# A change to a kernel

A Trainium2 kernel in raw Bass. Each change is traced through the code before it is run; then its result is given, and at the end why.

## The inputs

From the reference program:

~~~python
kernel_name = 'mk_hybrid_d1_jaxref_r4_621779'
_drawn_inputs = setup_inputs
def setup_inputs(seed: int=0):
    np.random.seed(seed)
    _w = jnp.asarray
    def _L0_attn_a_setup():
        import jax, jax.numpy as jnp
        import numpy as np
        NUM_HEADS = 16
        HIDDEN = 256
        HEAD_DIM = HIDDEN // NUM_HEADS
        GROUP_SIZE = 64
        def _attention(q, k, v, head_dim):
            scores = jnp.einsum('bghqd,bghkd->bghqk', q, k) / head_dim ** 0.5
            w = jax.nn.softmax(scores, axis=-1)
            return jnp.einsum('bghqk,bghkd->bghqd', w, v)
        key = jax.random.key(seed)
        k1, k2, k3 = jax.random.split(key, 3)
        hidden_states = jax.random.normal(k1, (2, 2048, HIDDEN), dtype=jnp.float32)
        w_qkv = jax.random.normal(k2, (3 * HIDDEN, HIDDEN), dtype=jnp.float32) * 0.02
        b_qkv = jax.random.normal(k3, (3 * HIDDEN,), dtype=jnp.float32) * 0.02
        return {'hidden_states': hidden_states, 'w_qkv': w_qkv, 'b_qkv': b_qkv}
    _L0_attn_a_in = _L0_attn_a_setup()
    def _L0_attn_b_setup():
        import jax, jax.numpy as jnp
        import numpy as np
        HIDDEN = 256
        HEADS = 16
        BATCH = 2
        SEQ = 512
        key = jax.random.key(seed)
        k1, k2, k3 = jax.random.split(key, 3)
        x = jax.random.normal(k1, (BATCH, SEQ, HIDDEN), dtype=jnp.float32)
        w_qkv = jax.random.normal(k2, (3 * HIDDEN, HIDDEN), dtype=jnp.float32)
        w_o = jax.random.normal(k3, (HIDDEN, HIDDEN), dtype=jnp.float32)
        return {'x': x, 'w_qkv': w_qkv, 'w_o': w_o}
    _L0_attn_b_in = _L0_attn_b_setup()
    def _L0_ffn_setup():
        import jax, jax.numpy as jnp
        import numpy as np
        key = jax.random.key(seed)
        k1, k2, k3, k4 = jax.random.split(key, 4)
        B, T, M = (4, 512, 256)
        E, F = (16, 1024)
        x = jax.random.normal(k1, (B, T, M), dtype=jnp.float32) * 0.02
        Wg = jax.random.normal(k2, (M, E), dtype=jnp.float32) * 0.02
        w1 = jax.random.normal(k3, (E, M, F), dtype=jnp.float32) * 0.02
        w2 = jax.random.normal(k4, (E, F, M), dtype=jnp.float32) * 0.02
        return {'x': x, 'Wg': Wg, 'w1': w1, 'w2': w2}
    _L0_ffn_in = _L0_ffn_setup()
    _d = {'L0_attn_a_hidden_states': _L0_attn_a_in['hidden_states'], 'L0_attn_a_w_qkv': _L0_attn_a_in['w_qkv'], 'L0_attn_a_b_qkv': _L0_attn_a_in['b_qkv'], 'L0_attn_b_w_qkv': _L0_attn_b_in['w_qkv'], 'L0_attn_b_w_o': _L0_attn_b_in['w_o'], 'L0_ffn_Wg': _L0_ffn_in['Wg'], 'L0_ffn_w1': _L0_ffn_in['w1'], 'L0_ffn_w2': _L0_ffn_in['w2']}
    _x0 = _d['L0_attn_a_hidden_states']
    _d['L0_attn_a_hidden_states'] = jax.random.normal(jax.random.fold_in(jax.random.key(seed), 1), (16, 1024, 256), dtype=_x0.dtype)
    del _x0
    return _d
def setup_inputs(seed=0):
    import zlib
    import numpy as np
    out = dict(_drawn_inputs(seed))
    spreads = {}
    factors = {}
    for name, (base, spread) in spreads.items():
        noise = np.random.default_rng([zlib.crc32(name.encode()), seed]).standard_normal(out[name].shape)
        drawn = base * np.exp(spread * noise) if base else spread * noise
        out[name] = jnp.asarray(drawn.astype(out[name].dtype))
    for name, factor in factors.items():
        out[name] = (out[name] * factor).astype(out[name].dtype)
    return out
~~~

## The kernel

This version passes the check below. Parts that the changes do not touch are left out, as marked.

~~~python
from contextlib import ExitStack
import concourse.bass as bass
from concourse import mybir
ALU = mybir.AluOpType
ACT = mybir.ActivationFunctionType
AX_X = mybir.AxisListType.X
F32 = mybir.dt.float32
F32R = mybir.dt.float32r
BF16 = mybir.dt.bfloat16
U32 = mybir.dt.uint32
EPS = 1e-5
def tools(nc, ctx, stage):
    own = []
    def sb(name, shape, dt):
        return ctx.enter_context(nc.sbuf_tensor(f"{stage}_{name}", shape, dt))
    def ps(name, shape):
        return ctx.enter_context(nc.psum_tensor(f"{stage}_{name}", shape, F32))
    def sem(name):
        own.append(nc.alloc_semaphore(f"{stage}_{name}"))
        return own[-1]
# ... lines 21 to 25 left out
def row(view, g):
    if isinstance(g, int):
        return view[g]
    letters = "a b c d e"[:2 * (len(view.shape) - 1) - 1]
    return view[bass.ds(g, 1)].rearrange(f"o {letters} -> (o {letters[0]}){letters[1:]}")
def after(eng, sem, value):
    if isinstance(value, int) and value <= 0:
        return
    eng.wait_ge(sem, value)
def groups(eng, n, body, apart=1):
# ... lines 36 to 45 left out
    def __init__(self, eng, sem, per, before=0):
        self.eng, self.sem, self.per, self.before, self.n = eng, sem, per, before, 0
# ... lines 48 to 56 left out
def three_pass(nc, out, operands, start=True, stop=True, **kw):
    last = None
    products = [p for a_hi, a_lo, b_hi, b_lo in operands for p in ((a_hi, b_hi), (a_hi, b_lo), (a_lo, b_hi))]
    for n, (a, b) in enumerate(products):
        last = nc.tensor.matmul(out, a, b, start=start and n == 0, stop=stop and n == len(products) - 1, **kw)
    return last
class Shared:
    def __init__(self, nc, ctx):
        self.ident = ctx.enter_context(nc.sbuf_tensor("ident", [128, 128], F32))
# ... lines 66 to 77 left out
    def settle(self, eng):
        eng.sem_inc(self.settled, 1)
def window_attention_stage(nc, T, x, wT, bias, att):
    N, D = x.shape
    G = 512
    NG = N // G
    H, HD, W = 16, 16, 32
# ... lines 85 to 87 left out
    with ExitStack() as ctx:
        sb, ps, sem = tools(nc, ctx, "a")
        X = [sb(f"x{s}", [128, 4, D], F32) for s in range(2)]
# ... lines 91 to 102 left out
        O = [sb(f"o{s}", [128, H, HD], F32) for s in range(2)]
# ... lines 104 to 110 left out
        w_hi = sb("w_hi", [128, 2, 3 * D], F32R)
        w_lo = sb("w_lo", [128, 2, 3 * D], F32R)
# ... lines 113 to 121 left out
        x_loaded, att_stored = [sem("x_loaded0"), sem("x_loaded1")], [sem("att_stored0"), sem("att_stored1")]
# ... lines 123 to 125 left out
        s_done, s_shifted, p_ready, pc_ready = sem("s_done"), sem("s_shifted"), sem("p_ready"), sem("pc_ready")
        pt_dve_ready, pt_act_ready = sem("pt_dve_ready"), sem("pt_act_ready")
        pv_done, oT_ready, turned = sem("pv_done"), sem("oT_ready"), sem("turned")
        o_ready, o_used, dve_seq, pool_seq = sem("o_ready"), sem("o_used"), sem("dve_seq"), sem("pool_seq")
# ... lines 130 to 182 left out
        def _(act):
# ... lines 184 to 205 left out
            def spread_keys(g, s, heads):
# ... lines 207 to 209 left out
                for h in range(*heads):
                    last = nc.scalar.activation(KBD[s][:, 0, :, h, :], KT[:, 0, :].rearrange("p (w k) -> p w k", w=NW), ACT.Copy,
                                                scale=head_mask[:, h:h + 1])
                if heads[1] == 8:
                    last.then_inc(first_keys_ready, 1)
            def exps(n, b):
                act.wait_ge(s_shifted, n + 1)
                nc.scalar.activation(PR[b][:], PR[b][:], ACT.Exp, scale=HD ** -0.5).then_inc(p_ready, 1)
# ... lines 218 to 234 left out
            def group(g, s, i):
                for t in range(4):
                    n = 4 * g + t
                    ahead = not last_ones(g, 1)
# ... lines 239 to 367 left out
        def _(pe):
# ... lines 369 to 376 left out
            def project(g, part):
# ... lines 378 to 384 left out
                else:
                    tok = slice(128 * (part - 4), 128 * (part - 4) + 128)
                    three_pass(nc, psQ[part % 2][:, 0:D], [(xhi[:, k, tok], xlo[:, k, tok], w_hi[:, k, 2 * D:], w_lo[:, k, 2 * D:])
                                                           for k in range(2)]).then_inc(proj_done, 1)
            def scores(g, s, t):
# ... lines 390 to 394 left out
                for c in range(2):
                    for w in range(4):
                        tok = slice(128 * t + 32 * w, 128 * t + 32 * w + 32)
# ... lines 398 to 400 left out
            def values(g, s, t):
                n = 4 * g + t
                if t == 0:
                    pe.wait_ge(proj_taken, 8 * g + 8)
                pe.wait_ge(pt_dve_ready, n + 1)
                pe.wait_ge(pt_act_ready, n + 1)
                after(pe, oT_ready, n)
                for c in range(4):
                    for h in range(4):
                        last = nc.tensor.matmul(psO[32 * h:32 * h + 32, c, :], VA[s][:, t, 4 * c + h, :], PT[t % 2][:, 4 * c + h, :],
                                                start=True, stop=True)
                last.then_inc(pv_done, 1)
# ... lines 413 to 452 left out
def routing_stage(nc, T, R, stage, x, Wg, table, att=None, x_out=None):
    N, D = x.shape
# ... lines 455 to 457 left out
    NG = N // G
# ... lines 459 to 464 left out
    with ExitStack() as ctx:
        sb, ps, sem = tools(nc, ctx, stage)
        X = [sb(f"x{s}", [128, TI, D], F32) for s in range(2)]
# ... lines 468 to 485 left out
        best = sb("best", [128, TI], F32)
# ... lines 487 to 490 left out
        first = sb("first", [128, TI], F32)
# ... lines 492 to 499 left out
        earlier = sb("earlier", [128, 128], BF16)
# ... lines 501 to 506 left out
        x_loaded = [sem(f"x_loaded{s}") for s in range(2)]
# ... lines 508 to 583 left out
        def _(dve):
# ... lines 585 to 587 left out
            def add_attention(g, s, i, t):
# ... lines 589 to 594 left out
                nc.vector.tensor_tensor(XO[s][:, t, :].rearrange("p (c d) -> p c d", d=16), X[s][:, t, :].rearrange("p (c d) -> p c d", d=16),
                                        A[s][:, :, t, :], ALU.add).then_inc(xo_ready, 1)
            def measure(g, s, i, t):
# ... lines 598 to 602 left out
                elif t == 0:
                    dve.wait_ge(x_loaded[s], 16 * (i + 1))
# ... lines 605 to 615 left out
            def normalise(g, s, i, t):
                if t == 0:
                    dve.wait_ge(rstd_ready, g + 1)
                    after(dve, xT_done, g - 1)
                last = nc.vector.tensor_scalar(XN[s][:, t, :], XO[s][:, t, :], mv[:, t, 0:1], rstd[:, t:t + 1], ALU.subtract, ALU.mult)
                if t == TI - 1:
                    last.then_inc(xn_ready, 1)
# ... lines 623 to 629 left out
            def group(g, s, i):
                ahead = next_is_there(g, 2)
# ... lines 632 to 642 left out
                nc.vector.tensor_tensor(below[:], psL[s][:], bc(mx), ALU.subtract).then_inc(below_ready, 1)
# ... lines 644 to 661 left out
                nc.vector.tensor_tensor(counted[1 - s][:], counted[s][:], count[:], ALU.add).then_inc(onehot_ready, 1)
# ... lines 663 to 666 left out
                nc.vector.reduce_sum(total[:], expd[:], AX_X).then_inc(total_ready, 1)
# ... lines 668 to 685 left out
                nc.vector.tensor_tensor(target_row[s][:], target[:], spot[:], ALU.add).then_inc(targets_ready, 1)
# ... lines 687 to 726 left out
def expert_stage(nc, T, R, stage, x, table, w1, w2):
    N = x.shape[0]
    E, D, F = w1.shape
# ... lines 730 to 732 left out
    NG = E * C // G
    NF = F // 128
    with ExitStack() as ctx:
        sb, ps, sem = tools(nc, ctx, stage)
        slots = sb("slots", [128, NG, TI, 2], U32)
        index = [sb(f"index{q}", [128, TI], U32) for q in range(4)]
# ... lines 739 to 755 left out
        Y = [sb(f"y{s}", [128, TI, D], F32) for s in range(2)]
        psT = ps("psT", [128, 2, 512])
        psH = [ps(f"psH{s}", [128, 512]) for s in range(2)]
        psE = [ps(f"psE{s}", [128, 4, D]) for s in range(2)]
# ... lines 760 to 765 left out
        h_used, y_ready, cleared = sem("h_used"), sem("y_ready"), sem("cleared")
        block = ctx.enter_context(nc.Block())
        def load_weights(sp, e):
            sp.dma_start(w1_raw[:], row(w1.rearrange("e (k p) f -> e p k f", p=128), e)).then_inc(w_loaded, 16)
            sp.dma_start(w2_raw[:], row(w2.rearrange("e (f p) d -> e p f d", p=128), e)).then_inc(w_loaded, 16)
# ... lines 771 to 790 left out
        def _(pool):
# ... lines 792 to 804 left out
            def scatter(g, s, q):
                pool.wait_ge(y_ready, g + 1)
# ... lines 807 to 822 left out
        def _(act):
# ... lines 824 to 826 left out
            def split_x_hi(g, s):
                act.wait_ge(xT_done, g + 1)
                after(act, h_done, NF * (g - 1))
                nc.scalar.activation(xhi[s][:], psT[:, :, 0:G], ACT.Copy).then_inc(hi_ready, 1)
            def split_w_hi(s, e, c):
# ... lines 832 to 835 left out
                nc.scalar.activation(quarter(hi[s], part), quarter(raw, part), ACT.Copy).then_inc(hi_written, 1)
# ... lines 837 to 855 left out
        def _(dve):
# ... lines 857 to 871 left out
            def normalise(g, q):
                dve.wait_ge(std_ready, g + 1)
                nc.vector.reciprocal(rstd[:], std[:]).then_inc(rstd_ready, 1)
                dve.wait_ge(rstd_ready, g + 1)
                after(dve, xT_done, g)
                for t in range(TI):
                    last = nc.vector.tensor_scalar(XN[:, t, :], XG[q][:, t, :], mv[:, t, 0:1], rstd[:, t:t + 1], ALU.subtract, ALU.mult)
                last.then_inc(xn_ready, 1)
            def split_x_lo(g, s):
                dve.wait_ge(hi_ready, g + 1)
                nc.vector.tensor_tensor(xlo[s][:], psT[:, :, 0:G], xhi[s][:].bitcast(F32), ALU.subtract).then_inc(lo_ready, 1)
            def split_w_lo(s, e, c):
                dve.wait_ge(hi_written, 4 * e + c + 1)
                raw, hi, lo, part = QUARTERS[c]
                nc.vector.tensor_tensor(quarter(lo[s], part), quarter(raw, part), quarter(hi[s], part).bitcast(F32),
                                        ALU.subtract).then_inc(w_ready, 1)
            def add_outputs(g, s, e, q):
# ... lines 889 to 893 left out
                last.then_inc(y_ready, 1)
# ... lines 895 to 907 left out
            def group(g, s, e, ws, q, turn):
                for f in range(NF):
                    dve.wait_ge(h_hi_ready, NF * g + f + 1)
                    nc.vector.scalar_tensor_tensor(out=h_lo[f % 2][:], in0=psH[f % 2][:, 0:G], scalar=0.0,
                                                   in1=h_hi[f % 2][:].bitcast(F32), op0=ALU.max, op1=ALU.subtract).then_inc(h_lo_ready, 1)
# ... lines 913 to 931 left out
        def _(pe):
# ... lines 933 to 948 left out
            def down(g, s, e, ws, f):
# ... lines 950 to 954 left out
                for t in range(TI):
                    tok = slice(128 * t, 128 * t + 128)
# ... lines 957 to 971 left out
def projection_stage(nc, T, stage, x, wT, qk, v):
    N, D = x.shape
    G = 512
    NG = N // G
    H, HD = 16, 16
# ... lines 977 to 979 left out
    with ExitStack() as ctx:
        sb, ps, sem = tools(nc, ctx, stage)
        X = [sb(f"x{s}", [128, 4, D], F32) for s in range(2)]
# ... lines 983 to 993 left out
        w_hi = sb("w_hi", [128, 2, 3 * D], F32R)
        w_lo = sb("w_lo", [128, 2, 3 * D], F32R)
# ... lines 996 to 999 left out
        x_loaded, qkv_stored = [sem(f"x_loaded{s}") for s in range(2)], [sem(f"qkv_stored{s}") for s in range(2)]
# ... lines 1001 to 1008 left out
        def _(sp):
            sp.dma_start(w_raw[:], wT.rearrange("(k p) n -> p k n", p=128)).then_inc(w_loaded, 16)
            for g in range(2):
                sp.dma_start(X[g][:], xg_[g]).then_inc(x_loaded[g], 16)
            def store_qkv(g, s, i):
                half = slice(G * s, G * s + G)
                sp.wait_ge(qk_lo_ready, 4 * g + 4)
                for part in range(2):
                    cs = slice(2 * part, 2 * part + 2)
                    for r, buf in ((2 * part, QKH), (2 * part + 1, QKL)):
                        sp.dma_start(row(qkb, i)[r, :, half].rearrange("(c p) n -> p c n", p=128), buf[s][:, cs, :].bitcast(F32)).then_inc(qkv_stored[s], 16)
                sp.wait_ge(v_ready, 2 * g + 2)
                sp.dma_start(row(vb, i)[:, :, 4 * s:4 * s + 4, :], VA[s][:]).then_inc(qkv_stored[s], 16)
            def group(g, s, i):
                if next_is_there(g, 2):
                    sp.wait_ge(xn_ready, g + 1)
                    sp.dma_start(X[s][:], row(xg_, g + 2)).then_inc(x_loaded[s], 16)
# ... lines 1026 to 1039 left out
        def _(act):
# ... lines 1041 to 1044 left out
            def split_hi(g, s):
                act.wait_ge(xT_done, g + 1)
                after(act, v_done, 2 * g - 2)
                nc.scalar.activation(xhi[s][:], psT[:], ACT.Copy).then_inc(hi_ready, 1)
# ... lines 1049 to 1051 left out
            def group(g, s, i):
                after(act, qkv_stored[s], 80 * i)
                for c in range(4):
                    act.wait_ge(qk_done, 4 * g + c + 1)
                    nc.scalar.activation(QKH[s][:, c, :], psQ[c % 2][:], ACT.Copy, scale=D ** -0.5).then_inc(qk_hi_ready, 1)
                    if c == 2 and next_is_there(g):
                        split_hi(g + 1, 1 - s)
                for c in range(2):
                    act.wait_ge(v_done, 2 * g + c + 1)
                    nc.scalar.activation(VA[s][:, :, 2 * c:2 * c + 2, 0:HD].rearrange("p h t d -> p t h d"),
                                         psV[c][:].rearrange("p t (h d) -> p t h d", h=H), ACT.Copy, scale=D ** -0.5).then_inc(v_ready, 1)
# ... lines 1063 to 1066 left out
        def _(dve):
            dve.wait_ge(w_loaded, 16)
            nc.vector.tensor_copy(w_hi[:], w_raw[:]).then_inc(w_hi_ready, 1)
            dve.wait_ge(w_hi_ready, 1)
            nc.vector.tensor_tensor(w_lo[:], w_raw[:], w_hi[:].bitcast(F32), ALU.subtract).then_inc(w_ready, 1)
            def measure(g, s, i):
                dve.wait_ge(x_loaded[s], 16 * (i + 1))
# ... lines 1074 to 1083 left out
            def normalise(g, s):
                dve.wait_ge(std_ready, g + 1)
                nc.vector.reciprocal(rstd[:], std[:]).then_inc(rstd_ready, 1)
                dve.wait_ge(rstd_ready, g + 1)
                after(dve, xT_done, g - 1)
                for t in range(4):
                    last = nc.vector.tensor_scalar(XN[s][:, t, :], X[s][:, t, :], mv[:, t, 0:1], rstd[:, t:t + 1],
                                                   ALU.subtract, ALU.mult)
                last.then_inc(xn_ready, 1)
            def split_lo(g, s):
                dve.wait_ge(hi_ready, g + 1)
                nc.vector.tensor_tensor(xlo[s][:], psT[:], xhi[s][:].bitcast(F32), ALU.subtract).then_inc(lo_ready, 1)
# ... lines 1096 to 1102 left out
            def group(g, s, i):
                for c in range(4):
                    dve.wait_ge(qk_hi_ready, 4 * g + c + 1)
                    nc.vector.scalar_tensor_tensor(out=QKL[s][:, c, :], in0=psQ[c % 2][:], scalar=D ** -0.5,
                                                   in1=QKH[s][:, c, :].bitcast(F32), op0=ALU.mult, op1=ALU.subtract).then_inc(qk_lo_ready, 1)
# ... lines 1108 to 1118 left out
        def _(pe):
# ... lines 1120 to 1128 left out
            def group(g, s, i):
                pe.wait_ge(lo_ready, g + 1)
                for c in range(4):
                    after(pe, qk_lo_ready, 4 * g + c - 1)
                    three_pass(nc, psQ[c % 2][:], [(w_hi[:, k, 128 * c:128 * c + 128], w_lo[:, k, 128 * c:128 * c + 128],
# ... lines 1134 to 1136 left out
                for c in range(2):
                    after(pe, v_ready, 2 * g + c - 1)
                    for t in range(2):
                        tok = slice(256 * c + 128 * t, 256 * c + 128 * t + 128)
                        last = three_pass(nc, psV[c][:, t, :], [(xhi[s][:, k, tok], xlo[s][:, k, tok], w_hi[:, k, 2 * D:], w_lo[:, k, 2 * D:])
                                                                for k in range(2)])
                    last.then_inc(v_done, 1)
            groups(pe, NG, group)
def attention_stage(nc, T, stage, x, qk, v, woT, out):
    N, D = x.shape
    S = 1024
    B = N // S
    H, HD = 16, 16
    PB = H // 2
    NP = B * PB
    KC = S // 128
# ... lines 1153 to 1160 stand in the diff
        sb, ps, sem = tools(nc, ctx, stage)
        Q = [sb(f"q{j}", [128, S], F32R) for j in range(4)]
        K = [sb(f"k{j}", [128, S], F32R) for j in range(4)]
        V = [sb(f"v{j}", [128, 2, KC, 32], F32) for j in range(4)]
        P = sb("p", [128, 4 * KC, 512], F32)
        best = [sb(f"best{s}", [128, 2, 2, KC], F32) for s in range(2)]
        mx = [sb(f"mx{s}", [128, 2 * KC], F32) for s in range(2)]
        nm = [sb(f"nm{s}", [2 * KC, 128], F32) for s in range(2)]
        nm_hi = [sb(f"nm_hi{s}", [2 * KC, 128], F32R) for s in range(2)]
        nm_lo = [sb(f"nm_lo{s}", [2 * KC, 128], F32R) for s in range(2)]
# ... lines 1171 to 1181 stand in the diff
        psM = [ps(f"psM{s}", [128, 2, 512]) for s in range(2)]
        psE = ps("psE", [128, 3, 512])
        psO = ps("psO", [128, 512])
# ... lines 1185 to 1191 stand in the diff
        oT_ready, t_done, o_ready, rden_ready = sem("oT_ready"), sem("t_done"), sem("o_ready"), sem("rden_ready")
        xo_done, xo_taken, xo_hi_ready, xo_lo_ready = sem("xo_done"), sem("xo_taken"), sem("xo_hi_ready"), sem("xo_lo_ready")
# ... lines 1194 to 1205 stand in the diff
            return isinstance(p, int) and p <= 0
        def batches(eng, pair):
# ... lines 1208 to 1225 stand in the diff
                for a in range(2):
                    r = 64 * a
                    sp.dma_start(Q[j][r:r + 32, :].bitcast(F32), row(qkp, pp)[a, 0:2]).then_inc(qkv_loaded[j], 16)
                    sp.dma_start(Q[j][r + 32:r + 48, :].bitcast(F32), row(qkp, pp)[a, 0]).then_inc(qkv_loaded[j], 16)
                    sp.dma_start(K[j][r:r + 16, :].bitcast(F32), row(qkp, pp)[a, 2]).then_inc(qkv_loaded[j], 16)
                    sp.dma_start(K[j][r + 16:r + 48, :].bitcast(F32), row(qkp, pp)[a, 2:4]).then_inc(qkv_loaded[j], 16)
                sp.dma_start(V[j][:], row(vp, pp)).then_inc(qkv_loaded[j], 16)
            def load_max(pp, j):
                sp.wait_ge(nm_lo_ready, pp + 1)
                for a in range(2):
# ... lines 1236 to 1254 stand in the diff
                    after(sp, e_done, pp * NG)
                    T.settle(sp)
                    after(sp, pv_done, pp * KC)
                    T.settle(sp)
# ... lines 1259 to 1270 stand in the diff
                for a in range(2):
                    last = nc.gpsimd.memset(K[j][64 * a + 32:64 * a + 64, :].bitcast(F32), 1.0)
            last.then_inc(ones_ready, 1)
            def split_max(p, j, turn_before):
                s = j % 2
                pool.wait_ge(nm_ready, p + 1)
                after(pool, max_loaded[(j + 2) % 4], turn_before * 64)
                T.settle(pool)
# ... lines 1279 to 1315 stand in the diff
            nc.scalar.activation(w_hi[:], w_raw[:], ACT.Copy).then_inc(w_hi_ready, 1)
            def take_max(p, j):
                act.wait_ge(mT_done, p + 1)
                after(act, nm_lo_ready, p - 1)
                nc.scalar.activation(nm[j % 2][:], psE[0:2 * KC, 2, 0:128], ACT.Copy, scale=-1.0).then_inc(nm_ready, 1)
            def exps(pp, g):
                u, n = GROUPS[g]
                act.wait_ge(e_done, NG * pp + g + 1)
                if (u + n - 1) % 4 < n:
                    after(act, pv_done, KC * (pp - 1) + (u + n - 1) // 4 + 1)
                src = psE[:, 0:2, :] if n == 2 else psE[:, 2:3, :]
                nc.scalar.activation(P[:, u:u + n, :], src, ACT.Exp, scale=HD ** -0.5).then_inc(p_ready, 1)
            def take_values(p):
# ... lines 1329 to 1375 stand in the diff
                                            best[j % 2][:, 1].rearrange("p a q -> p (a q)"), ALU.max).then_inc(mx_ready, 1)
            def normalise(p, pb, b):
                dve.wait_ge(t_done, p + 1)
# ... lines 1379 to 1399 stand in the diff
        def _(pe):
            def scores_by_query(mp, j, turn, qt, h):
                if qt == 0 and h == 0:
                    pe.wait_ge(qkv_loaded[j], (turn + 1) * 144)
                after(pe, m_taken, 16 * mp + 2 * qt + h - 1)
                for a in range(2):
                    r = slice(64 * a, 64 * a + QROW)
                    last = nc.tensor.matmul(psM[h][:, a, :], Q[j][r, 128 * qt:128 * qt + 128], K[j][r, 512 * h:512 * h + 512],
                                            start=True, stop=True)
                last.then_inc(m_done, 1)
            def max_rows(p, j):
                pe.wait_ge(mx_ready, p + 1)
                nc.tensor.transpose(psE[0:2 * KC, 2, 0:128], mx[j % 2][:], T.ident[:]).then_inc(mT_done, 1)
            def scores_by_key(pp, j, turn, g):
                u0, n = GROUPS[g]
                if g == 0:
                    pe.wait_ge(max_loaded[j], (turn + 1) * 64)
                after(pe, p_ready, NG * pp + (g - 1 if g >= 2 else (0 if g == 0 else -1)))
                for u in range(u0, u0 + n):
                    kc, half, a = u // 4, u // 2 % 2, u % 2
                    r = slice(64 * a, 64 * a + MROW)
                    last = nc.tensor.matmul(psE[:, u - u0 if n == 2 else 2, :], K[j][r, 128 * kc:128 * kc + 128],
                                            Q[j][r, 512 * half:512 * half + 512], start=True, stop=True)
                last.then_inc(e_done, 1)
            def values(pp, j, kc):
                pe.wait_ge(p_ready, NG * pp + HOLDS[4 * kc + 3] + 1)
                if kc == 0:
                    after(pe, o_ready, pp)
                for a in range(2):
                    for q in range(4):
                        last = nc.tensor.matmul(psO[32 * q:32 * q + 32, 256 * a:256 * a + 256], V[j][:, a, kc, :],
                                                P[:, 4 * kc + 2 * (q // 2) + a, 256 * (q % 2):256 * (q % 2) + 256],
                                                start=kc == 0 and a == 0, stop=kc == KC - 1, skip_group_check=True)
                last.then_inc(pv_done, 1)
            def turn_values(p):
                pe.wait_ge(oT_ready, p + 1)
# ... lines 1436 to 1505 stand in the diff
    NH = N // S * H
    def scratch(name, shape, dt=F32):
        return nc.dram_tensor(f"scratch_{name}", shape, dt, kind="Internal").ap()
    att, x1 = scratch("att", [N, D]), scratch("x1", [N, D])
    qk, v = scratch("qk", [4, NH, 16, S]), scratch("v", [NH, 128, S // 128, 32])
    with ExitStack() as ctx:
        T = Shared(nc, ctx)
        R = Router(nc, ctx, N)
        table = scratch("table", [R.E * R.C, 2], U32)
        window_attention_stage(nc, T, x, wqkv_aT, bqkv_a, att)
        routing_stage(nc, T, R, "r1", x, wg, table, att, x1)
        expert_stage(nc, T, R, "e1", x1, table, w1, w2)
        projection_stage(nc, T, "cp", x1, wqkv_bT, qk, v)
# ... lines 1519 to 1543 left out
~~~

## The check

Each version is built for the chip and then run in the instruction-level simulator with its race detector on. The run must end, and the outputs must be finite and agree with the reference within bounds. A version can fail by a data race, a semaphore race, a deadlock, NaN or inf, wrong values, a read of memory that it has not written, or a refusal by the build. The simulator fills memory that was never written with NaN and refuses most reads of bytes that still belong to an earlier tile. The race detector takes semaphore waits and drains, with what follows from them, as order. Queue order serves between TensorE's matmuls and transposes, except in the row-tile case below; on another engine it does not order a compute instruction's write after an earlier compute instruction's read, whatever the distance. It also counts as data races, when nothing orders them, two engines on one PSUM bank and 32-partition quadrant, reads included; two matmuls from different row tiles of one tiling mode into one bank and quadrant; and two Pool instructions in which different Q7 cores both read or both write the same 16 partitions, the cores being counted from each operand's start partition. A wait on an engine's compute instruction covers its earlier compute instructions. Most reads of SBUF or PSUM bytes last written under another tensor's name are refused, padding included.

## Change 1, to the kernel above

~~~diff
--- before.py
+++ after.py
@@ -1153,8 +1153,8 @@
     QROW, MROW = 48, 50
     NG = 21
     OUT_SCALE = S / float(S - 1) ** 0.5 * S ** -0.5 * D ** -0.5
-    xb = x.rearrange("(b q c p) d -> b c p q d", q=4, c=2, p=128)
-    ob = out.rearrange("(b q c p) d -> b c p q d", q=4, c=2, p=128)
+    xb = x.rearrange("(b q c p) d -> b c q p d", q=4, c=2, p=128)
+    ob = out.rearrange("(b q c p) d -> b c q p d", q=4, c=2, p=128)
     qkp = qk.rearrange("r (u x) d n -> u x r d n", x=2)
     vp = v.rearrange("(u x) p k w -> u p x k w", x=2)
     with ExitStack() as ctx:
@@ -1171,11 +1171,11 @@
         OT = sb("oT", [128, 512], F32)
         rden = sb("rden", [128, 2, KC], F32)
         O = sb("o", [128, KC, D], F32)
-        oT = sb("ofT", [128, 2, S], F32)
+        oT = [sb(f"ofT{s}", [128, 256], F32) for s in range(2)]
         oT_hi = sb("oT_hi", [128, 2, S], F32R)
         oT_lo = sb("oT_lo", [128, 2, S], F32R)
-        X = sb("x", [128, KC, D], F32)
-        Y = sb("y", [128, KC, D], F32)
+        X = [sb(f"x{r}", [128, D], F32) for r in range(4)]
+        Y = [sb(f"y{r}", [128, D], F32) for r in range(4)]
         w_raw = sb("w_raw", [128, 2, D], F32)
         w_hi = sb("w_hi", [128, 2, D], F32R)
         w_lo = sb("w_lo", [128, 2, D], F32R)
@@ -1185,7 +1185,8 @@
         w_loaded, w_hi_ready, w_ready, ones_ready = sem("w_loaded"), sem("w_hi_ready"), sem("w_ready"), sem("ones_ready")
         qkv_loaded = [sem(f"qkv_loaded{j}") for j in range(4)]
         max_loaded = [sem(f"max_loaded{j}") for j in range(4)]
-        x_loaded, y_stored = sem("x_loaded"), sem("y_stored")
+        x_loaded = [sem(f"x_loaded{r}") for r in range(4)]
+        y_stored = [sem(f"y_stored{r}") for r in range(4)]
         m_done, m_taken, mx_ready, mT_done = sem("m_done"), sem("m_taken"), sem("mx_ready"), sem("mT_done")
         nm_ready, nm_hi_ready, nm_lo_ready = sem("nm_ready"), sem("nm_hi_ready"), sem("nm_lo_ready")
         e_done, p_ready, pv_done = sem("e_done"), sem("p_ready"), sem("pv_done")
@@ -1194,12 +1195,9 @@
         wo_done, y_scaled, y_ready = sem("wo_done"), sem("y_scaled"), sem("y_ready")
         block = ctx.enter_context(nc.Block())
         GROUPS = [(3 * g // 2, 2) if g % 2 == 0 else ((3 * g + 1) // 2, 1) for g in range(NG)]
-        STEPS = [[g for g in range(NG) if 4 * i <= GROUPS[g][0] < 4 * i + 4] for i in range(KC)]
         HOLDS = [next(g for g in range(NG) if GROUPS[g][0] + GROUPS[g][1] > u) for u in range(4 * KC)]
-        MAX_AT = 15
-        XO_AT = [13, 15, 17, 19]
-        VALUES_AT = [7, 9, 10, 12, 14, 15, 17, 19]
-        WO_AT, WO_PAIR = 7, 2
+        LEAD = 6
+        OUT_AT, MAX_AT, VALUES_AT, NORM_AT = 9, 13, 4, 5
         def there(p, end=NP):
             return not (isinstance(p, int) and p >= end)
         def first(p):
@@ -1208,18 +1206,24 @@
             def batch(b):
                 for pb in range(PB):
                     pair(b * PB + pb, pb, b)
-            batch(0)
-            if B > 2:
-                with eng.Fori(1, B - 1) as b:
+            for b in range(min(2, B - 1)):
+                batch(b)
+            if B > 3:
+                with eng.Fori(2, B - 1) as b:
                     batch(b)
-            if B > 1:
-                batch(B - 1)
+            batch(B - 1)
         def ahead(pp, pb, i):
-            return (pp + 1, (pb + 1) % 4, i + 4) if i < 4 else (pp + 2, (pb + 2) % 4, i - 4)
+            return (pp + 1, (pb + 1) % 4, i + LEAD) if i < KC - LEAD else (pp + 2, (pb + 2) % 4, i + LEAD - KC)
         def turn_of(pp, pb, b, n):
             return b * 2 + (pb + n) // 4
-        def xo_unit(n):
-            return slice(512 * (n // 2), 512 * (n // 2) + 512), n % 2
+        def turned_unit(pp, pb):
+            return pp - 4, (pb + 4) % 8 // 4, pb % 4
+        def out_unit(pp, pb, b):
+            return pp - 9, (b - 1, pb - 1) if pb > 0 else (b - 2, PB - 1)
+        def has_turned(pp):
+            return not (isinstance(pp, int) and pp < 4)
+        def has_out(pp):
+            return not (isinstance(pp, int) and pp < 9)
         @block.sync
         def _(sp):
             def load_pair(pp, j):
@@ -1236,19 +1240,22 @@
                     r = 64 * a + QROW
                     sp.dma_start(Q[j][r:r + 1, :].bitcast(F32), nm_hi[j % 2][KC * a:KC * a + KC, :].bitcast(F32)).then_inc(max_loaded[j], 16)
                     sp.dma_start(Q[j][r + 1:r + 2, :].bitcast(F32), nm_lo[j % 2][KC * a:KC * a + KC, :].bitcast(F32)).then_inc(max_loaded[j], 16)
-            def store_out(b):
-                sp.wait_ge(y_ready, 4 * b + 4)
+            def load_x(b, n):
+                sp.dma_start(X[n % 4][:], row(xb, b)[n // 4, n % 4]).then_inc(x_loaded[n % 4], 16)
+            def store_out(u, b, n):
+                sp.wait_ge(y_ready, u + 1)
                 T.settle(sp)
-                for c in range(2):
-                    sp.dma_start(row(ob, b)[c], Y[:, 4 * c:4 * c + 4, :]).then_inc(y_stored, 16)
-            def load_x(b):
-                for c in range(2):
-                    sp.dma_start(X[:, 4 * c:4 * c + 4, :], row(xb, b)[c]).then_inc(x_loaded, 16)
+                sp.dma_start(row(ob, b)[n // 4, n % 4], Y[n % 4][:]).then_inc(y_stored[n % 4], 16)
+                if n < 4:
+                    load_x(b, n + 4)
+                elif there(b + 1, B):
+                    load_x(b + 1, n - 4)
             sp.wait_ge(ones_ready, 1)
             for p in range(3):
                 load_pair(p, p)
             sp.dma_start(w_raw[:], woT.rearrange("(k p) n -> p k n", p=128)).then_inc(w_loaded, 16)
-            load_x(0)
+            for n in range(4):
+                load_x(0, n)
             load_max(0, 0)
             def pair(pp, pb, b):
                 if there(pp + 3):
@@ -1259,12 +1266,15 @@
                     load_pair(pp + 3, (pb + 3) % 4)
                 if there(pp + 1):
                     load_max(pp + 1, (pb + 1) % 4)
-                if pb == 6 and not first(b):
-                    store_out(b - 1)
-                    load_x(b)
+                if has_out(pp):
+                    u, (ub, n) = out_unit(pp, pb, b)
+                    store_out(u, ub, n)
             batches(sp, pair)
-            store_out(B - 1)
-            sp.wait_ge(y_stored, 32 * B)
+            store_out(NP - 9, B - 2, PB - 1)
+            for n in range(PB):
+                store_out(PB * B - PB + n, B - 1, n)
+            for r in range(4):
+                sp.wait_ge(y_stored[r], 32 * B)
         @block.gpsimd
         def _(pool):
             for j in range(4):
@@ -1279,37 +1289,38 @@
                 nc.gpsimd.tensor_copy(nm_hi[s][:], nm[s][:]).then_inc(nm_hi_ready, 1)
                 pool.wait_ge(nm_hi_ready, p + 1)
                 nc.gpsimd.tensor_tensor(nm_lo[s][:], nm[s][:], nm_hi[s][:].bitcast(F32), ALU.subtract).then_inc(nm_lo_ready, 1)
-            def split_out(b, n):
-                span, k = xo_unit(n)
-                pool.wait_ge(xo_taken, 4 * b + n + 1)
-                after(pool, wo_done, 4 * b)
+            def split_out(u, slot, k, m, b):
+                span = slice(256 * m, 256 * m + 256)
+                pool.wait_ge(xo_taken, u + 1)
                 T.settle(pool)
-                nc.gpsimd.tensor_copy(oT_hi[:, k, span], oT[:, k, span]).then_inc(xo_hi_ready, 1)
-                pool.wait_ge(xo_hi_ready, 4 * b + n + 1)
-                nc.gpsimd.tensor_tensor(oT_lo[:, k, span], oT[:, k, span], oT_hi[:, k, span].bitcast(F32), ALU.subtract).then_inc(xo_lo_ready, 1)
-            def add_x(b, n):
-                pool.wait_ge(y_scaled, 4 * b + n + 1)
-                if n == 0:
-                    pool.wait_ge(x_loaded, 32 * b + 32)
-                rows = slice(2 * n, 2 * n + 2)
-                nc.gpsimd.tensor_tensor(Y[:, rows, :], Y[:, rows, :], X[:, rows, :], ALU.add).then_inc(y_ready, 1)
+                after(pool, wo_done, PB * (b - 1) + 2 * m + 2)
+                T.settle(pool)
+                nc.gpsimd.tensor_copy(oT_hi[:, k, span], oT[slot][:]).then_inc(xo_hi_ready, 1)
+                pool.wait_ge(xo_hi_ready, u + 1)
+                T.settle(pool)
+                nc.gpsimd.tensor_tensor(oT_lo[:, k, span], oT[slot][:], oT_hi[:, k, span].bitcast(F32), ALU.subtract).then_inc(xo_lo_ready, 1)
+            def add_x(u, b, n):
+                pool.wait_ge(x_loaded[n % 4], 16 * (2 * b + n // 4) + 16)
+                T.settle(pool)
+                pool.wait_ge(y_scaled, u + 1)
+                T.settle(pool)
+                nc.gpsimd.tensor_tensor(Y[n % 4][:], Y[n % 4][:], X[n % 4][:], ALU.add).then_inc(y_ready, 1)
             split_max(0, 0, 0)
             def pair(pp, pb, b):
-                late = not first(b)
-                if late and WO_PAIR <= pb < WO_PAIR + 4:
-                    add_x(b - 1, pb - WO_PAIR)
-                if late and pb == 0:
-                    split_out(b - 1, 0)
+                if has_out(pp):
+                    u, (ub, n) = out_unit(pp, pb, b)
+                    add_x(u, ub, n)
                 if there(pp + 1):
                     split_max(pp + 1, (pb + 1) % 4, turn_of(pp, pb, b, -1) + 1 if not first(pp) else 0)
-                if late and pb == 0:
-                    for n in range(1, 4):
-                        split_out(b - 1, n)
+                if has_turned(pp):
+                    u, k, m = turned_unit(pp, pb)
+                    split_out(u, pb % 2, k, m, b if pb >= 4 else b - 1)
             batches(pool, pair)
-            for n in range(4):
-                split_out(B - 1, n)
-            for n in range(4):
-                add_x(B - 1, n)
+            for m in range(4):
+                split_out(NP - 4 + m, m % 2, 1, m, B - 1)
+            add_x(NP - 9, B - 2, PB - 1)
+            for n in range(PB):
+                add_x(PB * B - PB + n, B - 1, n)
         @block.scalar
         def _(act):
             act.wait_ge(w_loaded, 16)
@@ -1329,47 +1340,42 @@
                 act.wait_ge(pv_done, KC * p + KC)
                 after(act, t_done, p)
                 nc.scalar.activation(OT[:], psO[:], ACT.Copy).then_inc(oT_ready, 1)
-            def take_out(b, n):
-                span, k = xo_unit(n)
-                act.wait_ge(xo_done, 4 * b + n + 1)
-                if n == 0:
-                    after(act, xo_lo_ready, 4 * b)
-                nc.scalar.activation(oT[:, k, span], psE[:, 2, :], ACT.Copy).then_inc(xo_taken, 1)
-            def scale_y(b, n):
-                act.wait_ge(wo_done, 4 * b + n + 1)
-                if n == 0:
-                    after(act, y_stored, 32 * b)
-                nc.scalar.activation(Y[:, 2 * n:2 * n + 2, :], psE[:, 2, :].rearrange("p (t d) -> p t d", t=2), ACT.Copy,
-                                     scale=OUT_SCALE).then_inc(y_scaled, 1)
+            def take_out(u, slot, bank):
+                act.wait_ge(xo_done, u + 1)
+                after(act, xo_lo_ready, u - 1)
+                nc.scalar.activation(oT[slot][:], bank[:, 128:384], ACT.Copy).then_inc(xo_taken, 1)
+            def scale_y(u, b, n, bank):
+                act.wait_ge(wo_done, u + 1)
+                after(act, y_stored[n % 4], 16 * (2 * b + n // 4))
+                nc.scalar.activation(Y[n % 4][:], bank[:, 0:256], ACT.Copy, scale=OUT_SCALE).then_inc(y_scaled, 1)
             take_max(0, 0)
             def pair(pp, pb, b):
-                late = not first(b)
-                for i in range(KC):
-                    for g in STEPS[i]:
-                        if late and g == WO_AT and WO_PAIR <= pb < WO_PAIR + 4:
-                            scale_y(b - 1, pb - WO_PAIR)
-                        if g == MAX_AT and there(pp + 1):
-                            take_max(pp + 1, (pb + 1) % 4)
-                        if late and pb == 0 and g in XO_AT:
-                            take_out(b - 1, XO_AT.index(g))
-                        exps(pp, g)
-                    if i == 1 and not first(pp):
+                for g in range(NG):
+                    if g == VALUES_AT and not first(pp):
                         take_values(pp - 1)
+                    if g == OUT_AT and has_out(pp):
+                        u, (ub, n) = out_unit(pp, pb, b)
+                        scale_y(u, ub, n, psE[:, 2, :])
+                    if g == MAX_AT and there(pp + 1):
+                        take_max(pp + 1, (pb + 1) % 4)
+                    if g == MAX_AT and has_turned(pp):
+                        take_out(pp - 4, pb % 2, psE[:, 2, :])
+                    exps(pp, g)
             batches(act, pair)
             take_values(NP - 1)
-            for n in range(4):
-                take_out(B - 1, n)
-            for n in range(4):
-                scale_y(B - 1, n)
+            for m in range(4):
+                take_out(NP - 4 + m, m % 2, psM[m // 2][:, m % 2, :])
+            scale_y(NP - 9, B - 2, PB - 1, psE[:, 0, :])
+            for n in range(PB):
+                scale_y(PB * B - PB + n, B - 1, n, psE[:, (n + 1) % 3, :])
         @block.vector
         def _(dve):
             dve.wait_ge(w_hi_ready, 1)
             nc.vector.tensor_tensor(w_lo[:], w_raw[:], w_hi[:].bitcast(F32), ALU.subtract).then_inc(w_ready, 1)
-            def maximum(mp, j, qt):
-                for h in range(2):
-                    dve.wait_ge(m_done, 16 * mp + 2 * qt + h + 1)
-                    nc.vector.reduce_max(best[j % 2][:, h, :, qt], psM[h][:], AX_X).then_inc(m_taken, 1)
-                if qt == KC - 1:
+            def maximum(mp, j, qt, h):
+                dve.wait_ge(m_done, 16 * mp + 2 * qt + h + 1)
+                nc.vector.reduce_max(best[j % 2][:, h, :, qt], psM[h][:], AX_X).then_inc(m_taken, 1)
+                if qt == KC - 1 and h == 1:
                     dve.wait_ge(m_taken, 16 * mp + 16)
                     after(dve, mT_done, mp - 1)
                     nc.vector.tensor_tensor(mx[j % 2][:], best[j % 2][:, 0].rearrange("p a q -> p (a q)"),
@@ -1379,21 +1385,20 @@
                 tv = psO[:].rearrange("p (a t w) -> p a t w", a=2, t=KC)
                 nc.vector.reciprocal(rden[:], tv[:, :, :, HD]).then_inc(rden_ready, 1)
                 dve.wait_ge(rden_ready, p + 1)
-                if pb == 0:
-                    after(dve, xo_taken, 4 * b)
+                if pb % 4 == 0:
+                    after(dve, xo_taken, PB * b + pb - 4)
                 nc.vector.tensor_tensor(O[:, :, 32 * pb:32 * pb + 32].rearrange("p t (a d) -> p a t d", a=2), tv[:, :, :, 0:HD],
                                         rden[:].unsqueeze(3).broadcast_to([128, 2, KC, HD]), ALU.mult).then_inc(o_ready, 1)
-            for qt in range(KC):
-                maximum(0, 0, qt)
-            for qt in range(4):
-                maximum(1, 1, qt)
+            for m in range(2 * (KC + LEAD)):
+                maximum(m // 16, m // 16, m % 16 // 2, m % 2)
             def pair(pp, pb, b):
                 for i in range(KC):
                     mp, j, qt = ahead(pp, pb, i)
-                    if there(mp):
-                        maximum(mp, j, qt)
-                    if i == 2 and not first(pp):
-                        normalise(pp - 1, (pb - 1) % PB, b if pb > 0 else b - 1)
+                    for h in range(2):
+                        if there(mp):
+                            maximum(mp, j, qt, h)
+                        if 2 * i + h == NORM_AT and not first(pp):
+                            normalise(pp - 1, (pb - 1) % PB, b if pb > 0 else b - 1)
             batches(dve, pair)
             normalise(NP - 1, PB - 1, B - 1)
         @block.tensor
@@ -1436,70 +1441,73 @@
                 for c in range(4):
                     last = nc.tensor.transpose(psO[:, 128 * c:128 * c + 128], OT[:, 128 * c:128 * c + 128], T.ident[:])
                 last.then_inc(t_done, 1)
-            def turn_out(b, n):
-                k = n % 2
-                if n == 0:
-                    pe.wait_ge(o_ready, PB * b + PB)
-                for t in range(4):
-                    last = nc.tensor.transpose(psE[:, 2, 128 * t:128 * t + 128], O[:, 4 * (n // 2) + t, 128 * k:128 * k + 128], T.ident[:])
+            def turn_out(k, m, needed, bank):
+                pe.wait_ge(o_ready, needed)
+                for t in range(2):
+                    last = nc.tensor.transpose(bank[:, 128 + 128 * t:256 + 128 * t], O[:, 2 * m + t, 128 * k:128 * k + 128], T.ident[:])
                 last.then_inc(xo_done, 1)
-            def project_out(b, n):
-                pe.wait_ge(xo_lo_ready, 4 * b + 2 * (n // 2) + 2)
-                for t in range(2):
-                    tok = slice(256 * n + 128 * t, 256 * n + 128 * t + 128)
-                    last = three_pass(nc, psE[:, 2, 256 * t:256 * t + 256],
-                                      [(oT_hi[:, k, tok], oT_lo[:, k, tok], w_hi[:, k, :], w_lo[:, k, :]) for k in range(2)])
-                last.then_inc(wo_done, 1)
-            for qt in range(KC):
-                for h in range(2):
-                    scores_by_query(0, 0, 0, qt, h)
-            for qt in range(4):
-                for h in range(2):
-                    scores_by_query(1, 1, 0, qt, h)
-                if qt == 1:
+            def project_out(b, n, bank):
+                pe.wait_ge(xo_lo_ready, PB * b + 5 + n // 2)
+                tok = slice(128 * n, 128 * n + 128)
+                three_pass(nc, bank[:, 0:256], [(oT_hi[:, k, tok], oT_lo[:, k, tok], w_hi[:, k, :], w_lo[:, k, :])
+                                                for k in range(2)]).then_inc(wo_done, 1)
+            for m in range(2 * (KC + LEAD)):
+                scores_by_query(m // 16, m // 16, 0, m % 16 // 2, m % 2)
+                if m == 20:
                     max_rows(0, 0)
             pe.wait_ge(w_ready, 1)
             pe.wait_ge(nm_ready, 1)
             def pair(pp, pb, b):
-                late = not first(b)
-                for i in range(KC):
-                    mp, mj, qt = ahead(pp, pb, i)
-                    for h in range(2):
-                        if there(mp):
-                            scores_by_query(mp, mj, turn_of(pp, pb, b, 1 if i < 4 else 2), qt, h)
-                        for g in STEPS[i][:1] if h == 0 else STEPS[i][1:]:
-                            if late and g == WO_AT and WO_PAIR <= pb < WO_PAIR + 4:
-                                pe.wait_ge(p_ready, NG * pp + g - 1)
-                                project_out(b - 1, pb - WO_PAIR)
-                                pe.wait_ge(y_scaled, 4 * (b - 1) + pb - WO_PAIR + 1)
-                            if g == MAX_AT and there(pp + 1):
-                                pe.wait_ge(p_ready, NG * pp + g - 1)
-                                max_rows(pp + 1, (pb + 1) % 4)
-                                pe.wait_ge(nm_ready, pp + 2)
-                            if late and pb == 0 and g in XO_AT:
-                                pe.wait_ge(p_ready, NG * pp + g - 1)
-                                turn_out(b - 1, XO_AT.index(g))
-                                pe.wait_ge(xo_taken, 4 * (b - 1) + XO_AT.index(g) + 1)
-                            scores_by_key(pp, pb % 4, turn_of(pp, pb, b, 0), g)
-                        if 2 * i + h in VALUES_AT:
-                            values(pp, pb % 4, VALUES_AT.index(2 * i + h))
-                        if 16 + 2 * i + h in VALUES_AT and not first(pp):
-                            values(pp - 1, (pb - 1) % 4, VALUES_AT.index(16 + 2 * i + h))
-                        if i == 2 and h == 1 and not first(pp):
-                            turn_values(pp - 1)
+                def query(m):
+                    mp, mj, qt = ahead(pp, pb, m // 2)
+                    if there(mp):
+                        scores_by_query(mp, mj, turn_of(pp, pb, b, 1 if m // 2 < KC - LEAD else 2), qt, m % 2)
+                def key(g):
+                    if g == OUT_AT and has_out(pp):
+                        pe.wait_ge(y_scaled, pp - 8)
+                    if g == MAX_AT and there(pp + 1):
+                        pe.wait_ge(nm_ready, pp + 2)
+                    if g == MAX_AT and has_turned(pp):
+                        pe.wait_ge(xo_taken, pp - 3)
+                    scores_by_key(pp, pb % 4, turn_of(pp, pb, b, 0), g)
+                def last_values(kc):
+                    if not first(pp):
+                        values(pp - 1, (pb - 1) % 4, kc)
+                def output():
+                    if has_out(pp):
+                        pe.wait_ge(p_ready, NG * pp + OUT_AT - 1)
+                        u, (ub, n) = out_unit(pp, pb, b)
+                        project_out(ub, n, psE[:, 2, :])
+                def turns():
+                    pe.wait_ge(p_ready, NG * pp + MAX_AT - 1)
+                    if has_turned(pp):
+                        u, k, m = turned_unit(pp, pb)
+                        turn_out(k, m, PB * b + 4 if pb >= 4 else PB * b, psE[:, 2, :])
+                    if there(pp + 1):
+                        max_rows(pp + 1, (pb + 1) % 4)
+                key(0), query(0), key(1), last_values(6)
+                key(2), query(1), key(3), last_values(7)
+                query(2), key(4), key(5), query(3), key(6), query(4), key(7)
+                if not first(pp):
+                    turn_values(pp - 1)
+                query(5), key(8), output(), query(6), query(7), key(9), key(10), values(pp, pb % 4, 0)
+                key(11), query(8), key(12), query(9), turns(), values(pp, pb % 4, 1)
+                query(10), key(13), key(14), values(pp, pb % 4, 2)
+                query(11), key(15), query(12), key(16), values(pp, pb % 4, 3)
+                key(17), query(13), key(18), values(pp, pb % 4, 4)
+                key(19), query(14), key(20), query(15), values(pp, pb % 4, 5)
             batches(pe, pair)
             for kc in range(6, KC):
                 values(NP - 1, (NP - 1) % 4, kc)
             turn_values(NP - 1)
+            pe.wait_ge(m_taken, 16 * NP)
             pe.wait_ge(p_ready, NG * NP)
-            for n in range(4):
-                after(pe, xo_taken, 4 * (B - 1) + n)
-                turn_out(B - 1, n)
-            for n in range(4):
-                if n == 0:
-                    pe.wait_ge(xo_taken, 4 * B)
-                after(pe, y_scaled, 4 * (B - 1) + n)
-                project_out(B - 1, n)
+            for m in range(4):
+                turn_out(1, m, NP, psM[m // 2][:, m % 2, :])
+            project_out(B - 2, PB - 1, psE[:, 0, :])
+            for n in range(PB):
+                pe.wait_ge(y_scaled, max(0, PB * B - PB + n - 2))
+                project_out(B - 1, n, psE[:, (n + 1) % 3, :])
 def hybrid_kernel(nc, x, wqkv_aT, bqkv_a, wqkv_bT, woT, wg, w1, w2, out):
     N, D = x.shape
     H, S = 16, 1024
~~~

### Trace

1. The diff in order:
- `xb`/`ob` change from `b c p q d` to `b c q p d`.
- `oT` becomes two [128, 256] tiles. `X` and `Y` become four [128, 256] tiles each, and `x_loaded`/`y_stored` become four semaphores each.
- Schedule: `STEPS` goes; `LEAD=6`, `OUT_AT=9`, `MAX_AT=13`, `VALUES_AT=4`, `NORM_AT=5` arrive. Batches 0 and 1 are unrolled, `Fori(2, 15)`, then batch 15. New helpers are `turned_unit`, `out_unit`, `has_turned`, `has_out`.
- sync: one store and one reload per unit.
- gpsimd: `split_out` and `add_x` per unit.
- scalar: `take_out`/`scale_y` per unit on psE bank 2, with psM and all psE banks in the tail.
- vector: halves, `normalise` placed by `NORM_AT`, new `xo_taken` wait.
- tensor: explicit order of keys, queries, values, `output()` and `turns()`; new tail.

2. Constants: B=16, NP=128, KC=8, NG=21. SBUF shrinks (`oT` 8 KiB to 2, `X` and `Y` 8 to 4 each). Semaphores grow by six in this stage.

3. Indices. A token is b·1024 + q·256 + c·128 + p. `values` puts query block q on partitions 32q. After `turn_values`, a psO column is 256a + 128c + 32q + w, so O's tile t is 4c+q. `row(xb, b)[n // 4, n % 4]` gives c=n//4, q=n%4, shape [128, 256]. They match. `row` on a five-dimensional view leaves four dimensions and two integer indices leave [p, d]. Closed.

4. Unit numbering. At pp=4 (b=0, pb=4), `turned_unit` gives (0, k=0, m=0), which needs `o_ready` 4. At pp=8 it gives (4, k=1, m=0) with `PB*b` = 8. So u = 8·batch + 4k + m. `out_unit` at pp=9 is (0, (0, 0)); at pp=16, (7, (0, 7)); at pp=127, (118, (14, 6)). The tail adds 119 and 120..127. The register loop starts at b=2, so `b-2` is never negative and both guards may be true there.

5. Are the queries still complete and ordered? The prologue runs m=0..27: pair 0 whole, pair 1 qt 0..5. Pair pp then runs pp+1 qt 6,7 and pp+2 qt 0..5. `m_done` counts continue, and `turn_of(..., 1 or 2)` switches at i=2 as `ahead` does. Pair pp+2 is loaded by sync in pair pp-1, before PE's `query(4)` of pair pp. `max_rows(0, 0)` at m=20 follows m=15, where `mx` becomes due. `best[j%2]` is rewritten for pair mp at pair mp-2, m=4; that `m_done` follows PE's `max_rows(mp-2)`, which waited `mx_ready`. The vector read-then-write is ordered by semaphores.

6. psE bank 2, middle pair. `output()` waits `p_ready, NG*pp + 8`: exponentials 0..7 are done, including group 7, the bank's last user. Key(8) uses banks 0 and 1. Key(9) waits `y_scaled, pp - 8`, the count for u=pp-9. ScalarE runs `scale_y` before `exps(9)`. `turns()` waits NG·pp+12, covering group 11; key(12) is in banks 0 and 1. Key(13) waits both `nm_ready, pp + 2` and `xo_taken, pp - 3`. Can PE write bank 2 while ScalarE reads it? `take_max` precedes `take_out` on ScalarE and waits `mT_done`, raised after `turn_out` and `max_rows` have both written. In pair 127 only `turn_out` writes. No collision. Columns 128:384 and 0:128 do not overlap either.

7. psO and P. `last_values(7)` comes after key(3). `take_values` is before `exps(4)` and waits `pv_done` 8pp, while key(4) and key(5) need only exponentials 2 and 3. Key(6) needs exponential 4, reached once values 7 have finished. `turn_values` comes after key(7). `normalise` follows maximum m=5, whose query PE issues right after `turn_values`. `values(pp, .., 0)` waits `o_ready, pp`, after query(7), which needs only m=5 taken. No cycle. `exps(16)` and `exps(18)` wait for values 6 and 7 of the previous pair, issued early. Values kc=0..5 wait on HOLDS groups 2,4,7,10,12,15, all issued earlier in the list.

8. O overwritten too early? `normalise` with pb=0 waits `xo_taken` 8b-4, so the k=0 units of batch b-1 are taken; with pb=4 it waits 8b, so k=1 too. Units k=1 turn at pairs 8b..8b+3 while columns 0:128 are written, and k=0 units turn while 128:256 are written: disjoint bytes. pb=1..3 follow the same wait.

9. `oT` slots. Unit u uses slot u%2 (pb and pp-4 share parity). `after(act, xo_lo_ready, u - 1)` means unit u-2's subtraction is done, and its earlier copy with it. `oT_hi[:, k, span]` is rewritten after `wo_done` 8(b-1)+2m+2, projections 2m and 2m+1 of the previous batch. `project_out` waits `PB*b + 5 + n//2`, which is unit 4+m of that batch plus one.

10. Does that wait make a deadlock? Projection n=7 of batch b-1 is at pair 8b+8, but `split_out` k=0, m=3 is at pair 8b+7, so Pool stops there until PE is one pair ahead. In pair 8b+7 Pool has already done `split_max(pp+1)`, so `max_loaded` for 8b+8 is met. PE up to `output()` then needs `xo_lo_ready` 8b, finished at pair 8b+3. ScalarE needs nothing later from Pool before `scale_y`. Sync's store at 8b+7 needs that pair's `add_x`, already done first. It advances.

11. The same at pair 127: unit 123 waits `wo_done` 120, raised only in the tail. PE's tail waits `oT_ready`, `m_taken` 2048, `p_ready`, `o_ready` 128, and its four `turn_out` calls write four distinct psM banks without waiting `xo_taken`. `project_out(14, 7)` needs `xo_lo_ready` 120: met. ScalarE takes unit 124 (needs 123: units 0..122) and stops at 125 (needs 124). PE's projection raises `wo_done` 120, Pool does 123 and later units, and ScalarE resumes. Closed without a cycle.

12. Tail banks: unit 119 bank 0, 120 bank 1, 121 bank 2, 122 bank 0. The wait at n=2 is `y_scaled` 120, unit 119 read; at n=3, 121, unit 120 read; at n=1, 119, unit 118 read from bank 2. `scale_y` uses the same `(n + 1) % 3`. psM is free after `m_taken, 16 * NP`.

13. X and Y. Unit (b, n) is load number 2b+n//4 in slot n%4, and `add_x` waits 16 times that plus 16. The reload follows `y_ready, u + 1`, so X has been read. `scale_y` waits `y_stored[n%4]` at 16(2b+n//4), exactly the prior stores of that slot. One DMA is in flight per semaphore, which meets the Trainium skill's DMA warning about two transfers sharing one. The end waits 32·16=512 per slot: two stores per batch. Batch 15, n≥4 reloads nothing because `there(16, 16)` is false.

14. Legality: in the new `split_out` and `add_x` Pool touches only SBUF `oT`, `X`, `Y`, `oT_hi`, `oT_lo`; the PSUM behind them is read by ScalarE, since by the Trainium skill on PSUM Pool cannot touch PSUM. Every matmul output fits one bank. The body of `T.settle` is one increment, and no printed wait reads it. Register pressure of the extra expressions cannot be counted from the lines.

15. Weighing: the riskiest access is `split_out` rewriting `oT_hi` one pair before the last projection of the old contents. `after(pool, wo_done, PB * (b - 1) + 2 * m + 2)` closes the race, and steps 10 and 11 show the wait is met. No fault was found, so the forecast is that it passes; what remains is build limits that the lines do not show.

Verdict before the run: it passes the check (chance of passing: 87 in 100).

### Result

The version passed the check. It also gave the right result on a Trainium2 chip.

## Why change 1 passed

A near version failed with a data race:

~~~text
PsumBankConflict: PSUM bank conflict (core 0): Activation READ(at_psE) and the earlier PE WRITE(at_psE) both use PSUM bank 6, partitions 0-31, and nothing orders them: the earlier instruction is PE instruction #13888 and engine Activation is only synchronized with PE instructions through #13886.
Prior Instruction I-16039 :  PE Matmult out=[dt.float32@at_psE_set+1280:[[1536, 128], [1, 128]]] in=[dt.float32@ident_set:[[128, 128], [1, 128]], dt.float32@at_o_set+256:[[2048, 128], [1, 128]]] start_tensor_calc=True stop_tensor_calc=True is_transpose=True tile_size=(128, 128) tile_position=(0, 0)  update:S[at_xo_done]++1
[cut]
~~~

From that version to this one:

~~~diff
--- before.py
+++ after.py
@@ -1481,9 +1481,9 @@
                 def turns():
                     pe.wait_ge(p_ready, NG * pp + MAX_AT - 1)
-                    if there(pp + 1):
-                        max_rows(pp + 1, (pb + 1) % 4)
                     if has_turned(pp):
                         u, k, m = turned_unit(pp, pb)
                         turn_out(k, m, PB * b + 4 if pb >= 4 else PB * b, psE[:, 2, :])
+                    if there(pp + 1):
+                        max_rows(pp + 1, (pb + 1) % 4)
                 key(0), query(0), key(1), last_values(6)
                 key(2), query(1), key(3), last_values(7)
~~~

In `turns()` two PE jobs write psE bank 2: `turn_out` fills columns 128 to 383 and `max_rows` columns 0 to 127. ScalarE's `take_max` waits on PE only through `act.wait_ge(mT_done, p + 1)` (its other wait, on `nm_lo_ready`, is for Pool), and `mT_done` is raised by `max_rows`. The passing version issues `turn_out` first. A wait on a PE instruction covers the earlier ones, so both writes are finished before the read. `take_out` follows on ScalarE, and `key(13)` waits for `nm_ready` and `xo_taken`.

The near version issued `max_rows` first, so `mT_done` said nothing about the transposes behind it. Its message names the PE write at `at_psE_set+1280`, which is 2·512 + 256, the second 128-column block of `turn_out`. The source `at_o_set+256` is tile 1 with k = 0, so m = 0. Activation was synchronized only through #13886, two PE instructions before #13888. That is likely `max_rows`, and the read is likely `take_max`; the message does not print the read's operands.

The columns are disjoint, yet the rule goes by bank and 32-partition quadrant. The check states it, and the Trainium skill on PSUM reports that such a pair raises `PSUM_COLLISION` on trn2. The near version on a chip: not run. The passing version gave the right result there.

The trace in hindsight. Step 6 decided it: "raised after `turn_out` and `max_rows` have both written" is exactly the order whose reversal raced in the near version. The recount agrees: `NG*pp + 12` covers groups 0 to 11, unit 123 waits `wo_done` 120, and the final store waits are 512 per slot. Step 15 named `split_out` on `oT_hi` as the riskiest access; the near run shows the bank shared by `turns()` to be the fragile place, which step 6 had already closed. Step 14 left register pressure open; the build settles it. The pass also agrees with the cycle arguments of steps 10 and 11.

To carry over. When two TensorE jobs are put into one PSUM bank and another engine waits on only one of them, check that the awaited job is issued last, even when the columns are disjoint.
